# A change to a kernel

A Trainium2 kernel in raw Bass. Each change is traced through the code before it is run; then its result is given, and at the end why.

## The inputs

The reference program's inputs, by name, type and shape:

~~~text
x: float32 [512, 512]
src: int32 [16384]
dst: int32 [16384]
edge_type_4: int32 [16384]
edge_weight: float32 [16384]
L0_gnn_W: float32 [512, 512]
L0_gnn_b: float32 [512]
L0_gnn_diffusion_weights: float32 [4]
L1_gnn_W_self: float32 [512, 512]
L1_gnn_b_self: float32 [512]
L1_gnn_W_rel: float32 [4, 512, 512]
L1_gnn_b_rel: float32 [4, 512]
L1_gnn_ln1_g: float32 [512]
L1_gnn_ln1_b: float32 [512]
L1_gnn_ln2_g: float32 [512]
L1_gnn_ln2_b: float32 [512]
L1_gnn_W_ffn1: float32 [512, 1024]
L1_gnn_b_ffn1: float32 [1024]
L1_gnn_W_ffn2: float32 [1024, 512]
L1_gnn_b_ffn2: float32 [512]
L2_gnn_weight: float32 [512, 512]
L2_gnn_bias: float32 [512]
L3_gnn_Wl1: float32 [512, 512]
L3_gnn_bl1: float32 [512]
L3_gnn_Wr1: float32 [512, 512]
L3_gnn_Wl2: float32 [512, 512]
L3_gnn_bl2: float32 [512]
L3_gnn_Wr2: float32 [512, 512]
~~~

## The kernel

This version passes the check below. Parts that the changes do not touch are left out, as marked.

~~~python
from contextlib import ExitStack
import concourse.bass as bass
from concourse import mybir
F32 = mybir.dt.float32
F32R = mybir.dt.float32r
BF16 = mybir.dt.bfloat16
F16 = mybir.dt.float16
I32 = mybir.dt.int32
ALU = mybir.AluOpType
ACT = mybir.ActivationFunctionType
AX = mybir.AxisListType
PE, DVE = mybir.EngineType.PE, mybir.EngineType.DVE
P = 128
N = 512
D = 512
E = 16384
R = 4
NT = N // P
KT = D // P
CH = E // P
# ... lines 21 to 38 stand in the diff
    with ExitStack() as keep:
        def sem(name):
            return keep.enter_context(nc.semaphore(name))
        def sb(name, shape, dt):
            return keep.enter_context(nc.sbuf_tensor(name, shape, dt))
        wall = sb("wall", [P, NT, OUT_R, N], F32)
        x = sb("x", [P, NT, D], F32)
        ident = sb("ident", [P, P], F32)
        ones = sb("ones", [P, P], F32)
        psum = [keep.enter_context(nc.psum_tensor(f"bank{i}", [P, 512], F32)) for i in range(8)]
        eye = sb("eye", [P, 2 * N - P], F32)
        eps = sb("eps", [P, 1], F32)
        slow_flag = sb("slow_flag", [P, 1], I32)
        def load_flag(engine, kind):
            return engine.to_reg(nc.values_load_multi_w_load_instructions(
                slow_flag[0:1, 0:1], [kind], min_val=0, max_val=1,
                skip_runtime_bounds_check_because="the chip writes 0 or 1")[1][0])
        build_matrices(nc, sem, wall, x, ident, ones, eye, eps, slow_flag, load_flag, psum, x_in, src_in, dst_in, typ_in,
                       wgt_in, w0_in, b0_in)
        run_blocks(nc, sem, wall, x, ident, ones, eye, eps, load_flag, psum, x_in, dw_in, wself_in, bself_in, wrel_in, brel_in,
                   g1_in, be1_in, g2_in, be2_in, wf1_in, bf1_in, wf2_in, bf2_in, w2_in, b2_in,
                   wl1_in, bl1_in, wr1_in, wl2_in, bl2_in, wr2_in, out)
def build_matrices(nc, sem, wall, x, ident, ones, eye, eps, slow_flag, load_flag, psum, x_in, src_in, dst_in, typ_in,
                   wgt_in, w0_in, b0_in):
    with ExitStack() as ctx:
# ... lines 64 to 76 stand in the diff
        viol = sb("viol", [P, 4], F32)
        first_chunk = sb("first_chunk", [P, NW], I32)
        stats = sb("stats0", [P, NT, 6], F32)
        mean_var = sb("mean_var0", [P, NT, 2], F32)
        std = sb("std0", [P, NT], F32)
        rstd = sb("rstd0", [P, NT], F32)
        shift = sb("shift0", [P, NT], F32)
        room = [wall[:, t, :, :].rearrange("p r n -> p (r n)") for t in range(NT)]
        key_iota_i = room[0][:, 0:R * N].bitcast(I32)
        h_t = room[0][:, 0:KT * N].rearrange("p (k n) -> p k n", k=KT)
        w0 = room[2][:, 0:KT * D].rearrange("p (k n) -> p k n", k=KT)
        h = room[3][:, 0:NT * D].rearrange("p (t n) -> p t n", t=NT)
        taken = [0]
        def small(*shape):
            size = 1
            for n in shape:
                size *= n
            ap = room[1][:, taken[0]:taken[0] + size]
            taken[0] += size
            return ap.rearrange("p (a b) -> p a b", a=shape[0]) if len(shape) == 2 else ap
        e_int = small(3, P).bitcast(I32)
        e_wgt = small(P)
# ... lines 99 to 110 stand in the diff
        const_set, const_ready = sem("const_set"), sem("const_ready")
        iota_ready, eye_set = sem("iota_ready"), sem("eye_set")
        edges_ready, edges_t_ready = sem("edges_ready"), sem("edges_t_ready")
        cmp_ready, cmp_sum_ready, plan_ready = sem("cmp_ready"), sem("cmp_sum_ready"), sem("plan_ready")
# ... lines 115 to 126 stand in the diff
            return nc.values_load_multi_w_load_instructions(
                first_chunk[0:1, bass.ds(i * UNROLL, UNROLL)], [kind], min_val=0, max_val=CH - WC,
                skip_runtime_bounds_check_because="clamped to that on the chip")[1]
        block = ctx.enter_context(nc.Block())
        @block.sync
        def _(sp):
            sp.dma_start(e_int[:, 0, :], dst_in.rearrange(chunked, e=P)).then_inc(dst_loaded, 16)
            sp.wait_ge(next_set, 1)
            sp.dma_start(next_dst_i[0:CH - 1, :], dst_in.rearrange(chunked, e=P)[1:CH, 0:1],
                         allow_slow_non_contiguous=True).then_inc(next_loaded, 16)
            sp.dma_start(x[:], x_in.rearrange("(t p) f -> p t f", p=P)).then_inc(x_loaded, 16)
            sp.dma_start(w0, w0_in.rearrange("(k p) n -> p k n", p=P)).then_inc(w0_loaded, 16)
        @block.gpsimd
# ... lines 140 to 171 stand in the diff
            act.dma_start(e_int[:, 2, :], typ_in.rearrange(chunked, e=P)).then_inc(typ_loaded, 16)
            act.dma_start(e_wgt, wgt_in.rearrange(chunked, e=P)).then_inc(wgt_loaded, 16)
            act.wait_ge(const_ready, 4)
            for t in range(NT):
# ... lines 176 to 182 left out
            for t in range(NT):
                act.wait_ge(t_ready, t + 1)
                act.activation(h_t[:, :, t * P:(t + 1) * P], t_bank[t % 2][:].rearrange("p (k n) -> p k n", k=KT),
                               ACT.Copy).then_inc(t_out, 1)
            act.wait_ge(plan_ready, 2)
# ... lines 188 to 213 stand in the diff
            def link(ins):
                links[0] += 1
                ins.then_inc(chain_sem, 1)
                dve.wait_ge(chain_sem, links[0])
            dve.wait_ge(dst_loaded, 16)
            dve.tensor_copy(e_f32[:, 0, :], e_int[:, 0, :]).then_inc(edges_ready, 1)
            dve.wait_ge(src_loaded, 16)
            dve.tensor_copy(e_f32[:, 1, :], e_int[:, 1, :]).then_inc(edges_ready, 1)
            dve.wait_ge(typ_loaded, 16)
            dve.scalar_tensor_tensor(e_f32[:, 2, :], e_int[:, 2, :], float(N), e_int[:, 0, :], ALU.mult, ALU.add)\
                .then_inc(edges_ready, 1)
            dve.wait_ge(edges_ready, 1)
            dve.wait_ge(const_ready, 3)
            dve.tensor_scalar(chunk_cmp[:, 0, :], win_lo[:], e_f32[:, 0, P - 1:P], None, ALU.is_gt).then_inc(cmp_ready, 1)
            link(dve.tensor_scalar(span[:, 0, :], win_lo[:], float(WD), None, ALU.add))
            dve.tensor_scalar(chunk_cmp[:, 1, :], span[:, 0, :], e_f32[:, 0, 0:1], None, ALU.is_gt).then_inc(cmp_ready, 1)
            dve.wait_ge(next_loaded, 16)
            link(dve.tensor_copy(next_dst[:], next_dst_i[:]))
            dve.tensor_tensor(viol[:, 1:2], e_f32[:, 0, P - 1:P], next_dst[:], ALU.is_gt).then_inc(cmp_ready, 1)
            link(dve.tensor_tensor(disorder[:, 0:P - 1], e_f32[:, 0, 0:P - 1], e_f32[:, 0, 1:P], ALU.is_gt))
            dve.tensor_reduce(viol[:, 0:1], disorder[:, 0:P - 1], AX.X, ALU.add).then_inc(cmp_ready, 1)
            dve.wait_ge(x_loaded, 16)
            for t in range(NT):
                link(dve.bn_stats(stats[:, t, :], x[:, t, :]))
                dve.bn_aggr(mean_var[:, t, :], stats[:, t, :]).then_inc(var_ready, 1)
            dve.wait_ge(std_ready, NT)
            link(dve.reciprocal(rstd[:], std[:]))
# ... lines 241 to 249 stand in the diff
            link(dve.tensor_copy(part_b[:, 1, :], rest[:, 0, :]))
            link(dve.tensor_tensor(rest[:, 1, :], rest[:, 0, :], part_b[:, 1, :], ALU.subtract))
            link(dve.tensor_copy(part_b[:, 2, :], rest[:, 1, :]))
            link(dve.tensor_copy(parts[:].rearrange("p c v -> p v c"), part_b))
# ... lines 254 to 293 stand in the diff
                for m in range(NT):
# ... lines 295 to 306 stand in the diff
                dve.memset(slow_src, 0.0).then_inc(slow_free, 1)
                with dve.Fori(0, R) as r:
                    with dve.Fori(0, CH) as c:
# ... lines 310 to 320 stand in the diff
                        dve.tensor_copy(wall[:, t, bass.ds(r, 1), :].squeeze(1), psum[t][:]).then_inc(slow_out, 1)
                dve.wait_ge(slow_cnt, 1)
                for t in range(NT):
                    dve.tensor_copy(wall[:, t, R, :], psum[NT + t][:]).then_inc(slow_cnt_out, 1)
        @block.tensor
        def _(pe):
            pe.wait_ge(const_ready, 4)
            pe.wait_ge(edges_ready, 2)
            pe.transpose(edge_bank[:, 0:P], e_f32[:, 1, :], ident[:]).then_inc(edges_t_ready, 1)
            pe.wait_ge(edges_ready, 3)
            pe.transpose(edge_bank[:, P:2 * P], e_f32[:, 2, :], ident[:]).then_inc(edges_t_ready, 1)
# ... lines 332 to 337 stand in the diff
                .then_inc(cmp_sum_ready, 1)
            for t in range(NT):
                pe.wait_ge(h_ready, t + 1)
                if t >= 2:
                    pe.wait_ge(t_out, t - 1)
                for k in range(KT):
                    ins = pe.transpose(t_bank[t % 2][:, k * P:(k + 1) * P], h[:, t, k * P:(k + 1) * P], ident[:])
                ins.then_inc(t_ready, 1)
            pe.wait_ge(w0_loaded, 16)
            for m in range(NT):
                pe.wait_ge(t_out, m + 1)
                for k in range(KT):
                    ins = pe.matmul(proj_bank[m][:], h_t[:, k, m * P:(m + 1) * P], w0[:, k, :],
                                    start=(k == 0), stop=(k == KT - 1))
                ins.then_inc(proj_ready, 1)
            pe.wait_ge(plan_ready, 2)
            slow = load_flag(pe, PE)
# ... lines 355 to 396 stand in the diff
                for t in range(NT):
                    pe.matmul(psum[NT + t][:], zeros[:, 0:P], zeros, start=True, stop=False)
                with pe.Fori(0, R) as r:
# ... lines 400 to 410 stand in the diff
                        ins = pe.matmul(psum[t][:], zeros[:, 0:P], zeros, start=False, stop=True)
                    ins.then_inc(slow_sum, 1)
                    pe.wait_ge(slow_out, r * NT + NT)
                for t in range(NT):
                    ins = pe.matmul(psum[NT + t][:], zeros[:, 0:P], zeros, start=False, stop=True)
                ins.then_inc(slow_cnt, 1)
# ... lines 417 to 422 left out
def run_blocks(nc, sem, wall, x, ident, ones, eye, eps, load_flag, psum, x_in, dw_in, wself_in, bself_in, wrel_in, brel_in,
               g1_in, be1_in, g2_in, be2_in, wf1_in, bf1_in, wf2_in, bf2_in, w2_in, b2_in,
               wl1_in, bl1_in, wr1_in, wl2_in, bl2_in, wr2_in, out):
    with ExitStack() as ctx:
        def sb(name, shape, dt):
            return ctx.enter_context(nc.sbuf_tensor(name, shape, dt))
        slots = sb("slots", [P, 8, KT * D], F32)
        def place(n, k=KT):
            return slots[:, n:n + k // KT, :].rearrange("p a (k n) -> p (a k) n", k=KT)
        wself, wrel = place(1), [place(2 + r) for r in range(R)]
        msg = [place(6), place(7), place(0), place(1)]
        wgt_sum = place(7)
        wf1 = slots[:, 2:4, :].rearrange("p a n -> p (a n)").rearrange("p (k n) -> p k n", k=KT)
        wf2 = place(4, GT)
        hid = place(6, GT)
        w2 = place(0)
        sage_raw = [place(1), place(2), place(3), place(4)]
        agg_t = [place(6), place(7)]
        def sage(q, k):
            return wall[:, k, q, :]
        count = [wall[:, t, R, :] for t in range(NT)]
        h = sb("h", [P, NT, D], F32)
        h_t = sb("h_t", [P, KT, N], F32)
        adj = sb("adj", [P, NT, N], F32R)
        hi = [sb(f"hi{i}", [P, NT, D], F32R) for i in range(2)]
        lo = [sb(f"lo{i}", [P, NT, D], F32R) for i in range(2)]
        cnt_r = sb("cnt_r", [P, NT, N], F32R)
        both_ways = sb("both_ways", [P, 2, N], F32)
        bias = sb("bias", [P, 6 + R, D], F32)
        bself, g1, be1, g2, be2, bf2 = (bias[:, i, :] for i in range(6))
        brel = [bias[:, 6 + r, :] for r in range(R)]
# ... lines 454 to 469 left out
        inv_cnt = sb("inv_cnt", [P, N], F32)
# ... lines 471 to 473 left out
        wrel_loaded = [sem(f"wrel{r}_loaded") for r in range(R)]
# ... lines 475 to 477 left out
        cnt_r_ready = sem("cnt_r_ready")
        wgt_add, self_biased, ffn_biased, ln2_biased = sem("wgt_add"), sem("self_biased"), sem("ffn_biased"), sem("ln2_biased")
# ... lines 480 to 502 left out
        main, t_bank, cnt_bank, misc_bank = psum[0:4], psum[4:6], psum[6], psum[7]
        hop_bank = [None, psum[0:4], psum[4:8], psum[0:4]]
# ... lines 505 to 510 left out
        def _(sp):
            sp.dma_start(dw[:], row(dw_in)).then_inc(dw_loaded, 16)
            sp.dma_start(wself, tiled(wself_in)).then_inc(wself_loaded, 16)
            for to, of in ((bself, bself_in), (g1, g1_in), (be1, be1_in), (g2, g2_in), (be2, be2_in), (bf2, bf2_in)):
                sp.dma_start(to, row(of)).then_inc(rows_loaded, 16)
            for r in range(R):
# ... lines 517 to 522 left out
            for r in range(R):
                sp.dma_start(wrel[r], tiled(wrel_in[r])).then_inc(wrel_loaded[r], 16)
            sp.wait_ge(msg_ready, R * NT)
# ... lines 526 to 538 left out
            sp.wait_ge(out_stored, 16 * NT)
        @block.gpsimd
        def _(pool):
            for t in range(NT):
                pool.wait_ge(hi_ready, t + 1)
                pool.tensor_tensor(lo[0][:, t, :], x[:, t, :], hi[0][:, t, :].bitcast(F32), ALU.subtract)\
                    .then_inc(lo_ready, 1)
            pool.tensor_tensor(wgt_sum, wall[:, :, 0, :], wall[:, :, 1, :], ALU.add).then_inc(wgt_add, 1)
            for r in range(2, R):
                pool.wait_ge(wgt_add, r - 1)
                pool.tensor_tensor(wgt_sum, wgt_sum, wall[:, :, r, :], ALU.add).then_inc(wgt_add, 1)
            pool.tensor_copy(cnt_r[:], wall[:, :, R, :]).then_inc(cnt_r_ready, 1)
            pool.wait_ge(rows_loaded, 16 * 6)
            for t in range(NT):
                pool.wait_ge(t_ready, use_of(H_REL, t) + 1)
                pool.tensor_tensor(h[:, t, :], h[:, t, :], bself, ALU.add).then_inc(self_biased, 1)
                pool.wait_ge(h_ready[TO_REL], t + 1)
                pool.tensor_tensor(x[:, t, :], x[:, t, :], be2, ALU.add).then_inc(ln2_biased, 1)
            pool.wait_ge(msg_out, R * NT)
            for to, of in ((b2, b2_in), (bl1, bl1_in), (bl2, bl2_in)):
                pool.dma_start(to, row(of)).then_inc(late_rows_loaded, 16)
            for t in range(NT):
                pool.wait_ge(t_ready, use_of(H_FFN, t) + 1)
                pool.tensor_tensor(h[:, t, :], h[:, t, :], bf2, ALU.add).then_inc(ffn_biased, 1)
            pool.wait_ge(late_rows_loaded, 16 * 3)
            for t in range(NT):
                pool.wait_ge(h_ready[TO_GCN], t + 1)
                pool.tensor_tensor(x[:, t, :], x[:, t, :], b2, ALU.add).then_inc(gcn_biased, 1)
            for t in range(NT):
                pool.wait_ge(h_ready[TO_SAGE], t + 1)
                pool.wait_ge(split_hi[0], t + 1)
                pool.tensor_tensor(x[:, t, :], x[:, t, :], bl2, ALU.add).then_inc(sage_biased, 1)
        @block.scalar
        def _(act):
# ... lines 573 to 579 left out
            def empty(use, to):
                act.wait_ge(t_ready, use + 1)
                act.activation(to, t_bank[use % 2][:].rearrange("p (a n) -> p a n", n=to.shape[-1]) if len(to.shape) == 3
                               else t_bank[use % 2][:], ACT.Copy).then_inc(t_out, 1)
# ... lines 584 to 587 left out
            for m in range(NT):
                act.activation(hi[0][:, m, :], x[:, m, :], ACT.Copy).then_inc(hi_ready, 1)
            act.wait_ge(inv_row_ready, 1)
            for i in range(1, HOPS):
                for m in range(NT):
                    act.wait_ge(hop_ready, (i - 1) * NT + m + 1)
                    act.activation(hi[i % 2][:, m, :], hop_bank[i][m][:], ACT.Copy, scale=inv_row[:, m:m + 1])\
# ... lines 595 to 612 left out
            for g in range(GT):
                act.wait_ge(up_ready, g + 1)
                act.activation(hid[:, g, :], main[g % 4][:], ACT.Gelu, bias=bf1[:, g:g + 1]).then_inc(up_out, 1)
# ... lines 616 to 623 left out
            for m in range(NT):
                act.wait_ge(sup_ready, m + 1)
                act.activation(hi[0][:, m, :], main[m][:], ACT.Copy, scale=inv_root[:, m:m + 1]).then_inc(sup_hi, 1)
# ... lines 627 to 648 left out
        def _(dve):
            links = [0]
            def link(ins):
                links[0] += 1
                ins.then_inc(chain_sem, 1)
                dve.wait_ge(chain_sem, links[0])
# ... lines 655 to 670 left out
            for t in range(NT):
                dve.wait_ge(cnt_t_ready, t + 1)
                half = misc_bank if t % 2 else cnt_bank
# ... lines 674 to 683 left out
            for m in range(NT):
                dve.tensor_scalar(h[:, m, :], x[:, m, :], dw[:, 0:1], None, ALU.mult).then_inc(acc_ready, 1)
            for i in range(1, HOPS + 1):
                for m in range(NT):
                    rows = hop_bank[i][m]
                    if i < HOPS:
                        dve.wait_ge(hi_ready, i * NT + m + 1)
                        dve.scalar_tensor_tensor(lo[i % 2][:, m, :], rows[:], inv_row[:, m:m + 1],
                                                 hi[i % 2][:, m, :].bitcast(F32), ALU.mult, ALU.subtract).then_inc(lo_ready, 1)
# ... lines 693 to 706 left out
            for m in range(NT):
                dve.wait_ge(self_ready, m + 1)
                dve.wait_ge(self_biased, m + 1)
                dve.tensor_tensor(h[:, m, :], main[m][:], h[:, m, :], ALU.add).then_inc(self_out, 1)
# ... lines 711 to 713 left out
            dve.tensor_scalar(out_deg[:], out_deg[:], 1.0, None, ALU.add).then_inc(deg_ready, 1)
            dve.wait_ge(rel_rows_loaded, 16 * R)
            for r in range(R):
                for m in range(NT):
                    dve.wait_ge(msg_ready, r * NT + m + 1)
                    dve.tensor_tensor(msg[r][:, m, :], main[m][:], brel[r], ALU.add).then_inc(msg_out, 1)
# ... lines 720 to 730 left out
            for m in range(NT):
                dve.wait_ge(down_ready, m + 1)
                dve.wait_ge(ffn_biased, m + 1)
                dve.tensor_tensor(h[:, m, :], main[m][:], h[:, m, :], ALU.add).then_inc(down_out, 1)
# ... lines 735 to 740 left out
            def gcn_adjacency(t):
                dve.wait_ge(cnt_t_ready, NT + t + 1)
                half = misc_bank if t % 2 else cnt_bank
                dve.scalar_tensor_tensor(adj[:, t, :], half[:], 0.0, eye_of(t), ALU.is_gt, ALU.add).then_inc(cnt_t_out, 1)
            dve.wait_ge(inv_root_ready, 1)
            for half in range(2):
# ... lines 747 to 749 left out
                for m in pair:
                    dve.wait_ge(sup_hi, m + 1)
                    dve.scalar_tensor_tensor(lo[0][:, m, :], main[m][:], inv_root[:, m:m + 1], hi[0][:, m, :].bitcast(F32),
                                             ALU.mult, ALU.subtract).then_inc(sup_out, 1)
# ... lines 754 to 772 left out
            for layer in range(2):
                for k in range(KT):
                    dve.wait_ge(mean_ready[layer], k + 1)
                    dve.tensor_tensor(agg_t[layer][:, k, :], main[k][:], inv_cnt[:], ALU.mult).then_inc(mean_out[layer], 1)
                for m in range(NT):
                    dve.wait_ge(sage_ready[layer], m + 1)
                    if layer == 0:
                        dve.wait_ge(late_rows_loaded, 16 * 3)
                        dve.tensor_tensor(h[:, m, :], main[m][:], bl1, ALU.add).then_inc(sage_out[0], 1)
                        if m > 0:
                            split_rows(1, m - 1, relu_ready)
                    else:
                        dve.wait_ge(sage_biased, m + 1)
                        dve.tensor_tensor(x[:, m, :], main[m][:], x[:, m, :], ALU.add).then_inc(sage_out[1], 1)
# ... lines 787 to 789 left out
        def _(pe):
            slow = load_flag(pe, PE)
            def fill(use, blocks):
                if use >= 2:
                    pe.wait_ge(t_out, use - 1)
                for i, b in enumerate(blocks):
                    ins = pe.transpose(t_bank[use % 2][:, i * P:(i + 1) * P], b, ident[:])
                ins.then_inc(t_ready, 1)
            def fill_h(what, t, ready):
                pe.wait_ge(ready, t + 1)
                fill(use_of(what, t), [h[:, t, k * P:(k + 1) * P] for k in range(KT)])
            def fill_sage(what, q, k):
                pe.wait_ge(sage_loaded[q], 16)
                fill(use_of(what, k), [sage_raw[q][:, o, k * P:(k + 1) * P] for o in range(KT)])
            def transposed(what, t):
                pe.wait_ge(t_out, use_of(what, t) + 1)
            def product(bank, pairs, start=True, stop=True):
                for i, (left, right) in enumerate(pairs):
                    ins = pe.matmul(bank, left, right, start=start and i == 0, stop=stop and i == len(pairs) - 1)
                return ins
            def tile(t):
                return slice(t * P, (t + 1) * P)
            def rows_by(weight, m):
                return [(h_t[:, k, tile(m)], weight[:, k, :]) for k in range(KT)]
            def transpose_counts(base, tiles):
                for t in tiles:
                    n = base + t
# ... lines 817 to 819 left out
                    for s in range(NT):
                        ins = pe.transpose(bank[:, tile(s)], count[s][:, tile(t)], ident[:])
                    ins.then_inc(cnt_t_ready, 1)
# ... lines 823 to 845 left out
            pe.wait_ge(wgt_add, R - 1)
            pe.wait_ge(acc_ready, (HOPS - 1 + 1) * NT)
            for m in range(NT):
                ins = product(cnt_bank[:, m:m + 1], [(wgt_sum[:, s, tile(m)], ones[:, 0:1]) for s in range(NT)])
            ins.then_inc(wgt_deg_ready, 1)
            pe.wait_ge(wself_loaded, 16)
            fill_h(H_REL, 0, h_ready[TO_REL])
            for m in range(NT):
# ... lines 854 to 857 left out
                product(main[m][:], rows_by(wself, m)).then_inc(self_ready, 1)
            for r in range(R):
                pe.wait_ge(wrel_loaded[r], 16)
                for m in range(NT):
# ... lines 862 to 864 left out
                        pe.wait_ge(msg_out, (r - 1) * NT + m + 1)
                    product(main[m][:], rows_by(wrel[r], m)).then_inc(msg_ready, 1)
            for m in range(NT):
                for r in range(R):
                    for s in range(NT):
                        if m == 0:
                            pe.wait_ge(msg_out, max(r * NT + s, (R - 1) * NT) + 1)
                        ins = pe.matmul(main[m][:], wall[:, s, r, tile(m)], msg[r][:, s, :],
                                        start=(r == 0 and s == 0), stop=(r == R - 1 and s == NT - 1))
                ins.then_inc(agg_ready, 1)
                if m > 0:
                    fill_h(H_FFN, m - 1, h_ready[MID])
            pe.wait_ge(wf1_loaded, 16)
            def up(g, nodes):
                return product(main[g % 4][:, nodes], [(wf1[:, k, tile(g)], h_t[:, k, nodes]) for k in range(KT)])
            transposed(H_FFN, NT - 2)
            for g in range(4):
                pe.wait_ge(agg_out, g + 1)
                up(g, slice(0, N - P))
# ... lines 884 to 886 left out
            for g in range(4):
                up(g, slice(N - P, N)).then_inc(up_ready, 1)
            for g in range(4, GT):
                pe.wait_ge(up_out, g - 3)
                up(g, slice(0, N)).then_inc(up_ready, 1)
            pe.wait_ge(wf2_loaded, 16)
            for m in range(NT):
                for g in range(GT):
# ... lines 895 to 898 left out
                    ins = pe.matmul(main[m][:], hid[:, g, tile(m)], wf2[:, g, :], start=(g == 0), stop=(g == GT - 1))
                ins.then_inc(down_ready, 1)
# ... lines 901 to 906 left out
            for m in range(NT):
                transposed(H_GCN, m)
                pe.wait_ge(down_out, m + 1)
                product(main[m][:], rows_by(w2, m)).then_inc(sup_ready, 1)
# ... lines 911 to 918 left out
            for m in range(NT):
                pairs = [(adj[:, s, tile(m)], part[0][:, s, :]) for part in (hi, lo) for s in range(NT)]
                product(main[m][:], pairs).then_inc(gcn_ready, 1)
# ... lines 922 to 924 left out
            product(cnt_bank[:], [(ones[:], count[s]) for s in range(NT)]).then_inc(cnt_ready, 1)
            def means(layer, exact):
                def rows_ready(s):
                    pe.wait_ge(split_ready[layer], s + 1)
                def pairs_of(k, s):
                    if exact:
                        return [(part[1 - layer][:, s, tile(k)], cnt_r[:, s, :]) for part in (hi, lo)]
                    return [(h[:, s, tile(k)], count[s])]
# ... lines 933 to 938 left out
                sums_over_nodes(main, pairs_of, rows_ready, mean_ready[layer], between)
            for layer in range(2):
                what = (H_SAGE1, H_SAGE2)[layer]
                if layer == 0:
# ... lines 943 to 945 left out
                    pe.wait_ge(cnt_r_ready, 1)
                else:
                    pe.wait_ge(sage_out[0], NT)
                with pe.If_eq(slow, 0):
                    means(layer, True)
                with pe.If_ne(slow, 0):
                    means(layer, False)
                wl, wr = 2 * layer, 2 * layer + 1
                for m in range(NT):
                    transposed(what, m)
                    pe.wait_ge(mean_out[layer], m + 1)
                    product(main[m][:], [(h_t[:, k, tile(m)], sage(wr, k)) for k in range(KT)], stop=False)
                    if m == 0:
                        pe.wait_ge(mean_out[layer], KT)
                    product(main[m][:], [(agg_t[layer][:, k, tile(m)], sage(wl, k)) for k in range(KT)], start=False)\
# ... lines 961 to 982 left out
~~~

## The check

Each version is built for the chip and then run in the instruction-level simulator with its race detector on. The run must end, and the outputs must be finite and agree with the reference within bounds. A version can fail by a data race, a semaphore race, a deadlock, NaN or inf, wrong values, a read of memory that it has not written, or a refusal by the build. The simulator fills memory that was never written with NaN and refuses most reads of bytes that still belong to an earlier tile.

## Change 1, to the kernel above

~~~diff
--- before.py
+++ after.py
@@ -21,18 +21,21 @@
 WD = 8
 NW = N // WD
 WC = 4
-V = 4
+V = 3
 WK = R * WD
+WM = V * WK + WD
 OUT_R = R + 1
 GROUP = 4
 UNROLL = 2 * GROUP
 RING = UNROLL
-HOT_WIN = CH // WC
+LEAD = CH // 4
+PACE = CH // NW
+HOT_WIN = (CH - LEAD) // PACE
 F1 = 2 * D
 GT = F1 // P
 EPS = 1e-5
 HOPS = 3
-assert N == D and V * WK == P and HOT_WIN % UNROLL == 0 and NW > HOT_WIN and E % P == 0
+assert N == D and WM <= P and HOT_WIN % UNROLL == 0 and NW > HOT_WIN and E % P == 0
 def gnn_program(nc, x_in, src_in, dst_in, typ_in, wgt_in, w0_in, b0_in, dw_in, wself_in, bself_in, wrel_in, brel_in,
                 g1_in, be1_in, g2_in, be2_in, wf1_in, bf1_in, wf2_in, bf2_in, w2_in, b2_in,
                 wl1_in, bl1_in, wr1_in, wl2_in, bl2_in, wr2_in, out):
@@ -64,13 +67,14 @@
         def sb(name, shape, dt):
             return ctx.enter_context(nc.sbuf_tensor(name, shape, dt))
         src_hot = sb("src_hot", [P, CH, N], BF16)
-        win = sb("win", [P, RING, WC, V, WK], BF16)
+        win = sb("win", [P, RING, WC, WM], BF16)
+        key_hot = sb("key_hot", [P, RING, WC, WK], BF16)
         z_sb = sb("z_sb", [P, GROUP, N], F32)
         key_iota = sb("key_iota", [P, R, N], F16)
         key_t = sb("key_t", [P, CH], F32)
         src_t = sb("src_t", [P, CH], F32)
-        parts = sb("parts", [P, CH, V - 1], F32)
-        fold = sb("fold", [P, OUT_R, WD], F32)
+        dst_t = sb("dst_t", [P, CH], F32)
+        parts = sb("parts", [P, CH, V], F32)
         win_lo = sb("win_lo", [P, NW], F32)
         next_dst_i = sb("next_dst_i", [P, 1], I32)
         next_dst = sb("next_dst", [P, 1], F32)
@@ -99,12 +103,12 @@
         e_f32 = small(3, P)
         wgt_t = small(CH)
         rest = small(2, CH)
-        part_b = small(V - 1, CH // 2).bitcast(BF16)
+        part_b = small(V, CH // 2).bitcast(BF16)
         chunk_cmp = small(2, NW)
         disorder = small(P)
         span = small(3, NW)
         b0 = small(D)
-        slow_src, slow_key, zeros = src_hot[:, 0, :], src_hot[:, 1:1 + V, :], src_hot[:, 1 + V, :]
+        slow_src, slow_key, zeros = src_hot[:, 0, :], src_hot[:, 1:2 + V, :], src_hot[:, 2 + V, :]
         dst_loaded, src_loaded, typ_loaded, wgt_loaded = (sem(f"{n}_loaded") for n in ("dst", "src", "typ", "wgt"))
         x_loaded, w0_loaded, b0_loaded = sem("x_loaded"), sem("w0_loaded"), sem("b0_loaded")
         next_set, next_loaded = sem("next_set"), sem("next_loaded")
@@ -115,12 +119,14 @@
         chain_sem = sem("build_chain")
         var_ready, std_ready, shift_ready, h_ready = sem("var0_ready"), sem("std0_ready"), sem("shift0_ready"), sem("h0_ready")
         t_ready, t_out, proj_ready, proj_out = sem("h0_t_ready"), sem("h0_t_out"), sem("proj_ready"), sem("proj_out")
-        hot_ready, win_hot, win_ready = sem("hot_ready"), sem("win_hot"), sem("win_ready")
-        z_ready, z_copied, folded, side_free = sem("z_ready"), sem("z_copied"), sem("folded"), sem("side_free")
+        hot_ready, key_hot_ready, dst_hot_ready, win_ready = (
+            sem("hot_ready"), sem("key_hot_ready"), sem("dst_hot_ready"), sem("win_ready"))
+        z_ready, z_copied, z_t_ready, summed, counted = (
+            sem("z_ready"), sem("z_copied"), sem("z_t_ready"), sem("summed"), sem("counted"))
         slow_free, slow_ready, slow_sum, slow_out = sem("slow_free"), sem("slow_ready"), sem("slow_sum"), sem("slow_out")
         slow_cnt, slow_cnt_out, slow_zero = sem("slow_cnt"), sem("slow_cnt_out"), sem("slow_zero")
         z_bank = proj_bank = psum[0:4]
-        out_bank = [psum[4:6], psum[6:8]]
+        z_t_bank = psum[4:8]
         t_bank, edge_bank, cmp_bank = psum[4:6], psum[6], psum[7]
         chunked = "(c e) -> c e"
         def load_starts(kind, i):
@@ -140,32 +146,36 @@
         def _(pool):
             pool.memset(next_dst_i[:], N).then_inc(next_set, 1)
             pool.memset(ident[:], 0.0).then_inc(const_set, 1)
-            pool.memset(fold[:], 0.0).then_inc(const_set, 1)
             pool.memset(ones[:], 1.0).then_inc(const_ready, 1)
             pool.memset(eps[:], EPS).then_inc(const_ready, 1)
             pool.iota(win_lo[:], pattern=[[WD, NW]], base=0, channel_multiplier=0,
                       allow_small_or_imprecise_dtypes=True).then_inc(const_ready, 1)
-            pool.wait_ge(const_set, 2)
+            pool.wait_ge(const_set, 1)
             pool.affine_select(out=ident[:], in_=ident[:], compare_op=ALU.not_equal, fill=1.0, base=0,
                                pattern=[[-1, P]], channel_multiplier=1).then_inc(const_ready, 1)
             pool.iota(key_iota_i, pattern=[[1, R * N]], base=0, channel_multiplier=0).then_inc(iota_ready, 1)
             pool.wait_ge(iota_ready, 1)
             pool.tensor_copy(key_iota[:].rearrange("p r n -> p (r n)"), key_iota_i).then_inc(iota_ready, 1)
-            for v in range(V - 1):
-                last = pool.affine_select(out=fold[:, 0:R, :], in_=fold[:, 0:R, :], compare_op=ALU.not_equal, fill=1.0,
-                                          base=-WK * v, pattern=[[-WD, R], [-1, WD]], channel_multiplier=1)
-                last.then_inc(const_set, 1)
-                pool.wait_ge(const_set, 3 + v)
-            for r in range(R):
-                last = pool.affine_select(out=fold[:, R, :], in_=fold[:, R, :], compare_op=ALU.not_equal, fill=1.0,
-                                          base=-WK * (V - 1) - WD * r, pattern=[[-1, WD]], channel_multiplier=1)
-                last.then_inc(const_set, 1)
-                pool.wait_ge(const_set, 2 + V + r)
             pool.dma_start(b0, b0_in.partition_broadcast(P)).then_inc(b0_loaded, 16)
             pool.memset(eye[:], 0.0).then_inc(eye_set, 1)
             pool.wait_ge(eye_set, 1)
             pool.affine_select(out=eye[:], in_=eye[:], compare_op=ALU.not_equal, fill=1.0, base=N - P,
                                pattern=[[-1, 2 * N - P]], channel_multiplier=1).then_inc(eye_set, 1)
+            pool.wait_ge(plan_ready, 2)
+            slow = load_flag(pool, mybir.EngineType.Pool)
+            def weigh(i):
+                starts = load_starts(mybir.EngineType.Pool, i)
+                for j in range(UNROLL):
+                    pool.wait_ge(key_hot_ready, i * UNROLL + j + 1)
+                    pool.wait_ge(dst_hot_ready, i * UNROLL + j + 1)
+                    hot = key_hot[:, j, :, :].unsqueeze(2).broadcast_to([P, WC, V, WK])
+                    wgt = parts[:, bass.ds(starts[j], WC), :].unsqueeze(3).broadcast_to([P, WC, V, WK])
+                    pool.tensor_tensor(win[:, j, :, 0:V * WK].rearrange("p c (v k) -> p c v k", v=V), hot, wgt, ALU.mult)\
+                        .then_inc(win_ready, 1)
+            with pool.If_eq(slow, 0):
+                weigh(0)
+                with pool.Fori(1, NW // UNROLL) as i:
+                    weigh(i)
         @block.scalar
         def _(act):
             act.dma_start(e_int[:, 1, :], src_in.rearrange(chunked, e=P)).then_inc(src_loaded, 16)
@@ -188,26 +198,25 @@
             slow = load_flag(act, mybir.EngineType.Activation)
             def copy_group(first, i, side):
                 for k in range(GROUP):
-                    j = side * GROUP + k
-                    act.wait_ge(z_ready, i * UNROLL + j + 1)
+                    w = i * UNROLL + side * GROUP + k
+                    act.wait_ge(z_ready, w + 1)
                     if not (first and side == 0):
-                        act.wait_ge(folded, i * UNROLL + j - GROUP + 1)
-                    act.activation(z_sb[:, k, :], z_bank[k][:], ACT.Copy).then_inc(z_copied, 1)
-                if not (first and side == 0):
-                    copy_out(i * UNROLL + (side - 1) * GROUP, 1 - side)
-            def copy_out(w0, side):
-                act.wait_ge(folded, w0 + GROUP)
-                for half in range(2):
-                    got = out_bank[side][half][:, 0:2 * OUT_R * GROUP * WD].rearrange("p (t r d) -> p t r d", t=2, r=OUT_R)
-                    act.activation(wall[:, 2 * half:2 * half + 2, :, bass.ds(w0 * WD, GROUP * WD)], got, ACT.Copy)\
-                        .then_inc(side_free, 1)
+                        act.wait_ge(z_t_ready, w - GROUP + 1)
+                    act.activation(z_sb[0:WM, k, :], z_bank[k][0:WM, :], ACT.Copy).then_inc(z_copied, 1)
+                    if not (first and side == 0):
+                        copy_counts(w - GROUP, k)
+            def copy_counts(w, k):
+                act.wait_ge(z_t_ready, w + 1)
+                got = z_t_bank[k][:, 0:NT * WM].rearrange("p (t m) -> p t m", t=NT)[:, :, V * WK:WM]
+                act.activation(wall[:, :, R, bass.ds(w * WD, WD)], got, ACT.Copy).then_inc(counted, 1)
             with act.If_eq(slow, 0):
                 for side in range(2):
                     copy_group(True, 0, side)
                 with act.Fori(1, NW // UNROLL) as i:
                     for side in range(2):
                         copy_group(False, i, side)
-                copy_out(NW - GROUP, 1)
+                for k in range(GROUP):
+                    copy_counts(NW - GROUP + k, k)
         @block.vector
         def _(dve):
             links = [0]
@@ -241,9 +250,10 @@
             for t in range(NT):
                 dve.tensor_scalar(shift[:, t:t + 1], mean_var[:, t, 0:1], rstd[:, t:t + 1], -1.0, ALU.mult, ALU.mult)\
                     .then_inc(shift_ready, 1)
-            dve.wait_ge(edges_t_ready, 3)
+            dve.wait_ge(edges_t_ready, 4)
             dve.tensor_copy(src_t[:], edge_bank[:, 0:P]).then_inc(edges_ready, 1)
             dve.tensor_copy(key_t[:], edge_bank[:, P:2 * P]).then_inc(edges_ready, 1)
+            dve.tensor_copy(dst_t[:], edge_bank[:, 3 * P:4 * P]).then_inc(edges_ready, 1)
             link(dve.tensor_copy(wgt_t, edge_bank[:, 2 * P:3 * P]))
             link(dve.tensor_copy(part_b[:, 0, :], wgt_t))
             link(dve.tensor_tensor(rest[:, 0, :], wgt_t, part_b[:, 0, :], ALU.subtract))
@@ -254,40 +264,49 @@
             dve.wait_ge(cmp_sum_ready, 1)
             link(dve.tensor_scalar(span[:, 0, :], cmp_bank[:, 0:NW], float(CH - WC), None, ALU.min))
             dve.tensor_copy(first_chunk[:], span[:, 0, :]).then_inc(plan_ready, 1)
+            link(dve.scalar_tensor_tensor(span[:, 2, :], win_lo[:], -float(PACE) / WD, span[:, 0, :], ALU.mult, ALU.add))
             link(dve.tensor_tensor(span[:, 1, :], cmp_bank[:, NW:2 * NW], span[:, 0, :], ALU.subtract))
-            link(dve.tensor_scalar(span[:, 2, :], span[:, 1, :], float(WC), None, ALU.is_gt))
+            link(dve.scalar_tensor_tensor(span[:, 2, :], span[:, 2, :], float(LEAD + PACE - 2 * WC), span[:, 1, :],
+                                          ALU.subtract, ALU.max))
+            link(dve.tensor_scalar(span[:, 2, :], span[:, 2, :], float(WC), None, ALU.is_gt))
             link(dve.tensor_reduce(viol[:, 2:3], span[:, 2, :], AX.X, ALU.add))
-            dve.tensor_copy(viol[:, 3:4], cmp_bank[:, 2 * NW:2 * NW + 1]).then_inc(side_free, 1)
-            dve.wait_ge(side_free, 1)
+            link(dve.tensor_copy(viol[:, 3:4], cmp_bank[:, 2 * NW:2 * NW + 1]))
             link(dve.tensor_tensor(span[:, 1, 0:1], viol[:, 2:3], viol[:, 3:4], ALU.add))
             dve.tensor_scalar(slow_flag[:], span[:, 1, 0:1], 0.0, None, ALU.is_gt).then_inc(plan_ready, 1)
             dve.wait_ge(plan_ready, 2)
             slow = load_flag(dve, DVE)
             dve.wait_ge(iota_ready, 2)
-            dve.wait_ge(edges_ready, 5)
+            dve.wait_ge(edges_ready, 6)
+            def source_hot(n):
+                dve.tensor_scalar(src_hot[:, bass.ds(n, 1), :].squeeze(1), key_iota[:, 0, :], src_t[:, bass.ds(n, 1)], None,
+                                  ALU.is_equal).then_inc(hot_ready, 1)
             def windows(first, i, side, starts, with_hots):
-                mine = range(side * GROUP, (side + 1) * GROUP)
-                for j in mine:
+                for j in range(side * GROUP, (side + 1) * GROUP):
+                    w = i * UNROLL + j
                     if with_hots:
-                        for c in range(WC):
-                            n = (i * UNROLL + j) * WC + c
-                            dve.tensor_scalar(src_hot[:, bass.ds(n, 1), :].squeeze(1), key_iota[:, 0, :],
-                                              src_t[:, bass.ds(n, 1)], None, ALU.is_equal).then_inc(hot_ready, 1)
+                        for c in range(PACE):
+                            source_hot(w * PACE + LEAD + c)
                     if not first:
-                        dve.wait_ge(z_ready, i * UNROLL + j - RING + 1)
-                    key = key_t[:, bass.ds(starts[j], WC)].unsqueeze(2).unsqueeze(3).broadcast_to([P, WC, R, WD])
-                    want = key_iota[:, :, bass.ds((i * UNROLL + j) * WD, WD)].unsqueeze(1).broadcast_to([P, WC, R, WD])
-                    dve.tensor_tensor(win[:, j, :, V - 1, :].rearrange("p c (r d) -> p c r d", r=R),
-                                      key, want, ALU.is_equal).then_inc(win_hot, 1)
-                for j in mine:
-                    dve.wait_ge(win_hot, i * UNROLL + j + 1)
-                    hot = win[:, j, :, V - 1, :].unsqueeze(2).broadcast_to([P, WC, V - 1, WK])
-                    wgt = parts[:, bass.ds(starts[j], WC), :].unsqueeze(3).broadcast_to([P, WC, V - 1, WK])
-                    dve.tensor_tensor(win[:, j, :, 0:V - 1, :], hot, wgt, ALU.mult).then_inc(win_ready, 1)
-            def pass_of_windows(first, i, with_hots):
+                        dve.wait_ge(z_ready, w - RING + 1)
+                    here = bass.ds(starts[j], WC)
+                    key = key_t[:, here].unsqueeze(2).unsqueeze(3).broadcast_to([P, WC, R, WD])
+                    want = key_iota[:, :, bass.ds(w * WD, WD)].unsqueeze(1).broadcast_to([P, WC, R, WD])
+                    dve.tensor_tensor(key_hot[:, j, :, :].rearrange("p c (r d) -> p c r d", r=R), key, want, ALU.is_equal)\
+                        .then_inc(key_hot_ready, 1)
+                    dst = dst_t[:, here].unsqueeze(2).broadcast_to([P, WC, WD])
+                    want = key_iota[:, 0, bass.ds(w * WD, WD)].unsqueeze(1).broadcast_to([P, WC, WD])
+                    dve.tensor_tensor(win[:, j, :, V * WK:WM], dst, want, ALU.is_equal).then_inc(dst_hot_ready, 1)
+            def sum_parts(w0):
+                for k in range(GROUP):
+                    dve.wait_ge(z_t_ready, w0 + k + 1)
+                    got = z_t_bank[k][:, 0:NT * WM].rearrange("p (t m) -> p t m", t=NT)[:, :, 0:V * WK]
+                    dve.tensor_reduce(wall[:, :, 0:R, bass.ds((w0 + k) * WD, WD)],
+                                      got.rearrange("p t (v r d) -> p t r d v", v=V, r=R), AX.X, ALU.add).then_inc(summed, 1)
+            def pass_of_windows(i, with_hots):
                 starts = load_starts(DVE, i)
                 for side in range(2):
-                    windows(first, i, side, starts, with_hots)
+                    sum_parts(i * UNROLL + (side - 3) * GROUP)
+                    windows(False, i, side, starts, with_hots)
             def projection():
                 dve.wait_ge(b0_loaded, 16)
                 dve.wait_ge(h_ready, NT)
@@ -295,12 +314,22 @@
                     dve.wait_ge(proj_ready, m + 1)
                     dve.tensor_tensor(x[:, m, :], proj_bank[m][:], b0, ALU.add).then_inc(proj_out, 1)
             with dve.If_eq(slow, 0):
-                pass_of_windows(True, 0, True)
+                for c in range(LEAD):
+                    source_hot(c)
+                starts = load_starts(DVE, 0)
+                for side in range(2):
+                    windows(True, 0, side, starts, True)
                 projection()
-                with dve.Fori(1, HOT_WIN // UNROLL) as i:
-                    pass_of_windows(False, i, True)
+                starts = load_starts(DVE, 1)
+                windows(False, 1, 0, starts, True)
+                sum_parts(0)
+                windows(False, 1, 1, starts, True)
+                with dve.Fori(2, HOT_WIN // UNROLL) as i:
+                    pass_of_windows(i, True)
                 with dve.Fori(HOT_WIN // UNROLL, NW // UNROLL) as i:
-                    pass_of_windows(False, i, False)
+                    pass_of_windows(i, False)
+                for w0 in range(NW - 3 * GROUP, NW, GROUP):
+                    sum_parts(w0)
             with dve.If_ne(slow, 0):
                 projection()
                 dve.memset(zeros, 0.0).then_inc(slow_zero, 1)
@@ -310,11 +339,11 @@
                         dve.wait_ge(slow_free, r * CH + c + 1)
                         dve.tensor_scalar(slow_src, key_iota[:, 0, :], src_t[:, bass.ds(c, 1)], None, ALU.is_equal)\
                             .then_inc(slow_ready, 1)
-                        for v in range(V - 1):
+                        for v in range(V):
                             dve.tensor_scalar(slow_key[:, v, :], key_iota[:, bass.ds(r, 1), :].squeeze(1),
                                               key_t[:, bass.ds(c, 1)], parts[:, bass.ds(c, 1), v], ALU.is_equal, ALU.mult)\
                                 .then_inc(slow_ready, 1)
-                        dve.tensor_scalar(slow_key[:, V - 1, :], key_iota[:, bass.ds(r, 1), :].squeeze(1),
+                        dve.tensor_scalar(slow_key[:, V, :], key_iota[:, bass.ds(r, 1), :].squeeze(1),
                                           key_t[:, bass.ds(c, 1)], None, ALU.is_equal).then_inc(slow_ready, 1)
                     dve.wait_ge(slow_sum, r + 1)
                     for t in range(NT):
@@ -332,6 +361,7 @@
             pe.wait_ge(wgt_loaded, 16)
             pe.transpose(edge_bank[:, 2 * P:3 * P], e_wgt, ident[:]).then_inc(edges_t_ready, 1)
             pe.wait_ge(cmp_ready, 4)
+            pe.transpose(edge_bank[:, 3 * P:4 * P], e_f32[:, 0, :], ident[:]).then_inc(edges_t_ready, 1)
             pe.matmul(cmp_bank[:, 0:2 * NW], ones[:], chunk_cmp.rearrange("p a w -> p (a w)"), start=True, stop=True)
             pe.matmul(cmp_bank[:, 2 * NW:2 * NW + 1], ones[:], viol[:, 0:1], start=False, stop=False, skip_group_check=True)
             pe.matmul(cmp_bank[:, 2 * NW:2 * NW + 1], ones[:], viol[:, 1:2], start=False, stop=True, skip_group_check=True)\
@@ -355,42 +385,43 @@
             def sum_group(first, i, side, starts, with_hots):
                 for k in range(GROUP):
                     j = side * GROUP + k
-                    pe.wait_ge(win_ready, i * UNROLL + j + 1)
+                    w = i * UNROLL + j
+                    pe.wait_ge(win_ready, w + 1)
                     if with_hots:
-                        pe.wait_ge(hot_ready, (i * UNROLL + j + 1) * WC)
+                        pe.wait_ge(hot_ready, w * PACE + LEAD + PACE)
                     if first and side == 0:
                         pe.wait_ge(proj_out, k + 1)
                     else:
-                        pe.wait_ge(z_copied, i * UNROLL + j - GROUP + 1)
+                        pe.wait_ge(z_copied, w - GROUP + 1)
                     for c in range(WC):
-                        ins = pe.matmul(z_bank[k][:], win[:, j, c, :, :].rearrange("p v k -> p (v k)"),
+                        ins = pe.matmul(z_bank[k][0:WM, :], win[:, j, c, :],
                                         src_hot[:, bass.ds(starts[j] + c, 1), :].squeeze(1), start=(c == 0), stop=(c == WC - 1))
                     ins.then_inc(z_ready, 1)
-            def fold_group(first, w0, side, freed):
-                if not first:
-                    pe.wait_ge(side_free, freed)
+            def transpose_group(first, w0):
                 for k in range(GROUP):
                     pe.wait_ge(z_copied, w0 + k + 1)
+                    if not first:
+                        pe.wait_ge(summed, w0 + k - GROUP + 1)
+                        pe.wait_ge(counted, w0 + k - GROUP + 1)
                     for t in range(NT):
-                        col = (t % 2) * OUT_R * GROUP * WD
-                        to = out_bank[side][t // 2][:, col:col + OUT_R * GROUP * WD]
-                        to = to.rearrange("p (r w d) -> p r w d", r=OUT_R, w=GROUP)
-                        ins = pe.matmul(to[:, :, k, :], z_sb[:, k, t * P:(t + 1) * P], fold[:], start=True, stop=True)
-                    ins.then_inc(folded, 1)
-            def pass_of_windows(first, i, with_hots):
+                        ins = pe.transpose(z_t_bank[k][:, t * WM:(t + 1) * WM], z_sb[0:WM, k, t * P:(t + 1) * P],
+                                           ident[0:WM, 0:WM])
+                    ins.then_inc(z_t_ready, 1)
+            def pass_of_windows(i, with_hots):
                 starts = load_starts(PE, i)
                 for side in range(2):
-                    sum_group(first, i, side, starts, with_hots)
-                    if not (first and side == 0):
-                        fold_group(first, i * UNROLL + (side - 1) * GROUP, 1 - side, 1 + (2 * i + side - 2) * 2)
+                    sum_group(False, i, side, starts, with_hots)
+                    transpose_group(False, i * UNROLL + (side - 1) * GROUP)
             with pe.If_eq(slow, 0):
-                pe.wait_ge(const_set, 2 + V - 1 + R)
-                pass_of_windows(True, 0, True)
+                starts = load_starts(PE, 0)
+                sum_group(True, 0, 0, starts, True)
+                sum_group(True, 0, 1, starts, True)
+                transpose_group(True, 0)
                 with pe.Fori(1, HOT_WIN // UNROLL) as i:
-                    pass_of_windows(False, i, True)
+                    pass_of_windows(i, True)
                 with pe.Fori(HOT_WIN // UNROLL, NW // UNROLL) as i:
-                    pass_of_windows(False, i, False)
-                fold_group(False, NW - GROUP, 1, 1 + 2 * (NW // GROUP - 2))
+                    pass_of_windows(i, False)
+                transpose_group(False, NW - GROUP)
             with pe.If_ne(slow, 0):
                 pe.wait_ge(proj_out, NT)
                 pe.wait_ge(slow_zero, 1)
@@ -400,11 +431,11 @@
                     for t in range(NT):
                         pe.matmul(psum[t][:], zeros[:, 0:P], zeros, start=True, stop=False)
                     with pe.Fori(0, CH) as c:
-                        pe.wait_ge(slow_ready, (r * CH + c + 1) * (V + 1))
+                        pe.wait_ge(slow_ready, (r * CH + c + 1) * (V + 2))
                         for t in range(NT):
-                            for v in range(V - 1):
+                            for v in range(V):
                                 pe.matmul(psum[t][:], slow_src[:, t * P:(t + 1) * P], slow_key[:, v, :], start=False, stop=False)
-                            ins = pe.matmul(psum[NT + t][:], slow_src[:, t * P:(t + 1) * P], slow_key[:, V - 1, :],
+                            ins = pe.matmul(psum[NT + t][:], slow_src[:, t * P:(t + 1) * P], slow_key[:, V, :],
                                             start=False, stop=False)
                         ins.then_inc(slow_free, 1)
                     for t in range(NT):
~~~

### Trace

1. Hunks in order.
   - Constants: V=3, WK=32, WM=104, LEAD=32, PACE=2, HOT_WIN=(128-32)/2=48.
   - SBUF: `win` becomes [P,8,4,104]; `key_hot` and `dst_t` are added; `fold` goes; `parts` keeps three values.
   - Semaphores: `win_hot`, `folded`, `side_free` go; `key_hot_ready`, `dst_hot_ready`, `z_t_ready`, `summed`, `counted` come. `z_t_bank` is psum[4:8].
   - Pool: fold construction goes and `weigh` multiplies weights into `win`.
   - ACT: copies 104 rows of z and the count columns.
   - DVE: `dst_t`, a new slow test, source hots ahead, key and dst hots, `sum_parts`.
   - PE: a fourth edge transpose, 104-column matmuls, transposes replacing fold matmuls.
   - Slow path: V+1 slices, renumbered.

2. Does SBUF still fit? Kept tensors: wall 40960, x 8192, ident and ones 1024, eye 3584, eps and flag 8, giving 53768 bytes. Build tensors: src_hot 131072, win 6656, key_hot 2048, z_sb 8192, key_iota 4096, key_t/src_t/dst_t 1536, parts 1536, win_lo 256, next pair 8, viol 16, first_chunk 256, statistics 176, giving 155848. The total is 209616. The Trainium skill's SBUF page gives about 208 KiB usable, so a little over 3,000 bytes remain. `small` takes 2432 of 2560 words, with `part_b` still 192 words.

3. Edge transposes. PE writes `edge_bank[:, 3 * P:4 * P]` after `cmp_ready` 4; DVE made all four increments earlier in its queue, before `dve.wait_ge(edges_t_ready, 4)`. No cycle. `edges_ready` counts 3+3=6, matching `dve.wait_ge(edges_ready, 6)`. PE then writes bank 7 while DVE reads bank 6, so those accesses differ in bank.

4. The plan. win_lo=8w, times -0.25 is -2w. The fused op yields max(first-2w-26, chunks), compared with >4. The fast path therefore needs first <= 2w+30 and at most four chunks. PE waits for `w * PACE + LEAD + PACE` = 2w+34 source hots and reads up to first+3 <= 2w+33, index below 2w+34. Window 0: 34 hots, highest index 33. Window 47: wait 128, and DVE has made 32+96=128. From window 48 all exist. The `side_free` wait that ordered `viol[:, 3:4]` is replaced by `link`.

5. Pool's operands. `weigh` starts after `plan_ready` 2, which follows the linked write of `parts` and both `first_chunk` and `slow_flag`. All operands are SBUF and have three free dims. A one-hot bf16 times a part with bf16 value is exact. With fold gone, `const_set` 1 covers the ident memset; `const_ready` still reaches 4.

6. Ring reuse. For window w, DVE waits `z_ready` w-7 before writing `key_hot[j]` and the dst columns. That z group required `win_ready` w-7, so Pool's old read is finished as well. Pool's write to columns 0:96 follows `dst_hot_ready` w+1, raised after the same wait. PE waits only on `win_ready`, which Pool raises after both hots. Window 8 in slot 0 waits for `z_ready` 1; window 63 in slot 7 waits for 56. Ordered.

7. Can PE, ACT and DVE lock?
   - PE sums 0-3, 4-7, transposes 0-3. ACT's copy of window 4 needs `z_t_ready` 1, which transpose 0 gives.
   - PE sums 8-11 with `z_copied` 5..8, then transposes 4-7 needing `summed` 1..4 and `counted` 1..4. DVE reaches `sum_parts(0)` after windows 8-11, which need only `z_ready` 1..4.
   - i=2: `sum_parts(4)`, windows 16-19, `sum_parts(8)`, windows 20-23. PE's sum 16, then transpose 12, needs `summed` 9..12, supplied by `sum_parts(8)` after transpose 8.
   - Last: i=7 side 1 does `sum_parts(48)`; the tail does 52, 56, 60. PE's transpose 60 needs `summed` 57..60, from `sum_parts(56)`. ACT's final counts are 60-63. Totals 64 agree.

8. Transpose shapes and values. z_sb[0:104, 128 columns] with ident[0:104,0:104] gives [128,104]; four fill 416 of 512 columns in one bank. Only rows 0:104 of `z_bank` and `z_sb` are read, and all are written. Row order is v*32+r*8+d, so "p t (v r d) -> p t r d v" reduced over v lands at wall[t, r, 8w+d]. Rows 96..103 hold dst equality, equal to the old sum over relations. The reduce source has four free dims, within the skill's 4-D operand layout; the output has three and is fp32.

9. Early writes into `wall` over scratch rooms. Any `z_t_ready` follows side 0 of `sum_group`, which waited `proj_out` 1..4. Hence b0, h_t and w0 have been read; h was read by the earlier transposes. key_iota_i was consumed at `iota_ready` 2. The other temporaries ended before the plan. DVE writes relations 0-3 and ACT writes row R, which are disjoint.

10. PSUM banks. PE overwrites `z_t_bank[k]` only after `summed` and `counted` of w-4. The initial use follows `t_out` 4 and `plan_ready` 2. One pairing is left: `act.wait_ge(z_t_ready, w + 1)` and `dve.wait_ge(z_t_ready, w0 + k + 1)` release ACT and DVE reads of the same bank and partitions, with no line between them. The Trainium skill's PSUM page states that ScalarE-read against VectorE-read collides on silicon, disjoint columns included. The check here is a simulator with a race detector; two reads conflict in data with nothing. Whether it counts read against read as a bank conflict is not shown, so this remains an open risk.

11. Slow path. Per chunk 1+3+1=5 increments equal V+2; slices 1..4 and `zeros` at 5 are the former places. DVE has one more `load_starts` (eight registers); no limit is printed.

12. Weighing. Values, ring, counts and space trace clean. The riskiest new access is the pair of unordered reads of `z_t_bank[k]`; the PE's waits on `summed` and `counted` close the write against both readers, though not the readers against each other. If anything is reported first, a bank conflict there is likeliest. The expectation is a pass, with that reservation.

Verdict before the run: it passes the check (chance of passing: 68 in 100).

### Result

The version failed with a data race.

~~~text
PsumBankConflict: PSUM bank conflict (core 0): Activation READ(bank4) and the earlier DVE READ(bank4) both use PSUM bank 4, partitions 0-31, and nothing orders them: the earlier instruction is DVE instruction #128 and engine Activation is only synchronized with DVE instructions through #111.
Prior Instruction I-789 : DVE TensorReduce wait:S[z_t_ready]>=1 out=[dt.float32@wall_set:[[10240, 128], [2560, 4], [512, 4], [1, 8]]] in=[dt.float32@bank4_set:[[512, 128], [104, 4], [1, 32], [32, 3]]] op=AluOpType.add axis=AxisListType.X  update:S[summed]++1
Current Instruction I-340 : ACT Activation wait:S[z_t_ready]>=1 out=[dt.float32@wall_set+2048:[[10240, 128], [2560, 4], [1, 8]]] in=[dt.float32@bank4_set+96:[[512, 128], [104, 4], [1, 8]], 0, 1, 0] func=ActivationFunctionType.Copy  update:S[counted]++1
~~~

## Trying a fix

Step 10 found it: DVE's TensorReduce (I-789) and ACT's Activation (I-340) both wait for `z_t_ready` 1, then read bank 4; ACT knows DVE only through #111, not #128. `copy_counts` must wait for the matching `summed`; the PE's waits already order the next use.

~~~diff
--- before.py
+++ after.py
@@ -207,5 +207,5 @@
                         copy_counts(w - GROUP, k)
             def copy_counts(w, k):
-                act.wait_ge(z_t_ready, w + 1)
+                act.wait_ge(summed, w + 1)
                 got = z_t_bank[k][:, 0:NT * WM].rearrange("p (t m) -> p t m", t=NT)[:, :, V * WK:WM]
                 act.activation(wall[:, :, R, bass.ds(w * WD, WD)], got, ACT.Copy).then_inc(counted, 1)
~~~

Each count copy now follows that window's reduction, hence its transpose; the next transpose into the bank still waits for `counted`. The new risk is a lock: ACT's copy of window 4 precedes its wait for `summed` 1, and `sum_parts(0)` needs only transposes 0-3 and windows 8-11, whose `z_ready` 1..4 exist. Later groups and the tail repeat this order. A fault beyond the first report is the remaining doubt. Chance of passing: 84 in 100.

The patched version passed the check.

The run confirms the patch, a cure: it passed, though not run on a chip. It gives up the overlap of a window's two reads, and ACT's next `z_sb` copy now queues behind the reduce. PE's own `summed` wait became redundant. The forecast's "needs only transposes 0-3 and windows 8-11" is false: DVE's first eight windows and `projection()` also precede `sum_parts(0)`; they hold up no cycle. The printed lines show no other place to mend.

## Why change 1 failed

The deciding rule is in the message and on the Trainium skill's PSUM page: two engines on one bank and quadrant need an order, reads against reads included, even on disjoint columns. Before the change, ACT alone read `out_bank` in the window loop, so no such pair existed.

A chip would be harmed whenever the reads overlap: the page measures ScalarE-read against VectorE-read as `PSUM_COLLISION`, mostly with wrong data.

The trace in hindsight. Step 10 found the exact pair, then discounted it: "two reads conflict in data with nothing" and "Whether it counts read against read as a bank conflict is not shown". It had just cited the page on which such reads collide. That rule, with no DVE-to-ACT wait between the reads, should have settled the forecast as a failure. Step 12 nevertheless forecast a pass with the fault ranked as a reservation.

The sums in step 2 (209616 bytes, 2432 words), the index bound of step 4 and the semaphore counts of step 7 recount correctly.

To carry over. When a change lets two engines use one PSUM bank, two reads included, look for a wait that orders the two uses on shared quadrants; disjoint columns, a common PE semaphore that releases both, and a guarded PE rewrite do not supply it.
